# A change to a kernel

A Trainium2 kernel in Tile for eight cores. Each change is traced through the code before it is run; then its result is given, and at the end why.

## The inputs

From the reference program:

~~~python
kernel_name = 'mk_conv_seq_d2_conv_nchw512_r4_034d18'
~~~

The reference program's inputs, by name, type and shape, before any split over the cores:

~~~text
x: bfloat16 [32, 128, 32, 32]
L0_conv_W_theta: bfloat16 [64, 128]
L0_conv_b_theta: bfloat16 [64]
L0_conv_W_phi: bfloat16 [64, 128]
L0_conv_b_phi: bfloat16 [64]
L0_conv_W_fuse: bfloat16 [128, 128]
L0_conv_b_fuse: bfloat16 [128]
L1_conv_gn_w: bfloat16 [128]
L1_conv_gn_b: bfloat16 [128]
L1_conv_q_w: bfloat16 [128, 128]
L1_conv_q_b: bfloat16 [128]
L1_conv_k_w: bfloat16 [128, 128]
L1_conv_k_b: bfloat16 [128]
L1_conv_v_w: bfloat16 [128, 128]
L1_conv_v_b: bfloat16 [128]
L1_conv_p_w: bfloat16 [128, 128]
L1_conv_p_b: bfloat16 [128]
~~~

## The kernel

This version passes the check below.

~~~python
import numpy as np
import concourse.bass as bass
import concourse.tile as tile
from concourse import mybir
from concourse.libnrt import get_dma_mask_from_physical
from concourse.replica_groups import logical_to_physical_core_id
BF = mybir.dt.bfloat16
F32 = mybir.dt.float32
ALU = mybir.AluOpType
ACTF = mybir.ActivationFunctionType
ET = mybir.EngineType
N_CORES = 8
NIMG = 4
C = 128
HW = 1024
NK = HW // 128
EPS = 1e-5
GROUPS = [(0, 3), (3, 3), (6, 2)]
LAST_GROUPS = [(0, 2), (2, 2), (4, 2), (6, 2)]
CHUNKS = {3: 2, 2: 4}
def steps_of(groups):
    return [(g, k, CHUNKS[n]) for g, (_, n) in enumerate(groups) for k in range(0, NK, CHUNKS[n])]
SUM_LO, SUM_HI = 2.0 ** -80, 2.0 ** 80
def input_shard_spec():
    return {"x": (("core_a", "core_b", "hbm"), None, None, None)}
def kernel(tc: tile.TileContext, ins: dict, outs: list) -> None:
    nc = tc.nc
    x = ins["x"]
    out = outs[0]
    xv = x.rearrange("n c h w -> n c (h w)")
    ov = out.rearrange("n c h w -> c n (h w)")
    with (
        tc.tile_pool(name="const", bufs=1) as cp,
        tc.tile_pool(name="xp", bufs=1) as xp,
        tc.tile_pool(name="work", bufs=2) as wp,
        tc.tile_pool(name="pp", bufs=4) as pp,
        tc.tile_pool(name="small", bufs=4) as sp,
        tc.psum_pool(name="ps_s", bufs=2) as ps_s,
        tc.psum_pool(name="ps_o", bufs=2) as ps_o,
        tc.psum_pool(name="ps_m", bufs=2) as ps_m,
    ):
        xs = [xp.tile([C, HW], BF, name=f"x{i}") for i in range(NIMG)]
        def ld(eng, name, shape, src):
            t = cp.tile(shape, BF, name=name)
            eng.dma_start(out=t[:], in_=src)
            return t
        col = lambda ap: ap.rearrange("(p o) -> p o", o=1)
        w_th = ld(nc.sync, "w_th", [64, C], ins["L0_conv_W_theta"][:, :])
        w_ph = ld(nc.scalar, "w_ph", [64, C], ins["L0_conv_W_phi"][:, :])
        for h in range(2):
            nc.sync.dma_start(out=xs[0][:, h * 512:(h + 1) * 512], in_=xv[0][:, h * 512:(h + 1) * 512])
        w_fu = ld(nc.scalar, "w_fu", [C, C], ins["L0_conv_W_fuse"][:, :])
        warm = cp.tile([C, 512], BF, name="warm")
        nc.vector.memset(warm[:], 0.0)
        ident = cp.tile([C, C], BF, name="ident")
        nc.vector.memset(ident[:], 1.0)
        nc.gpsimd.affine_select(out=ident[:], in_=ident[:], compare_op=ALU.is_equal, fill=0.0,
                                base=0, pattern=[[-1, C]], channel_multiplier=1)
        b_th = ld(nc.gpsimd, "b_th", [64, 1], col(ins["L0_conv_b_theta"]))
        b_fu = ld(nc.gpsimd, "b_fu", [C, 1], col(ins["L0_conv_b_fuse"]))
        nc.sync.dma_start(out=xs[1][:], in_=xv[1])
        w_q = ld(nc.sync, "w_q", [C, C], ins["L1_conv_q_w"][:, :])
        w_k = ld(nc.sync, "w_k", [C, C], ins["L1_conv_k_w"][:, :])
        w_v = ld(nc.sync, "w_v", [C, C], ins["L1_conv_v_w"][:, :])
        w_p = ld(nc.sync, "w_p", [C, C], ins["L1_conv_p_w"][:, :])
        gn_w = ld(nc.gpsimd, "gn_w", [C, 1], col(ins["L1_conv_gn_w"]))
        gn_b = ld(nc.gpsimd, "gn_b", [C, 1], col(ins["L1_conv_gn_b"]))
        q_b = ld(nc.gpsimd, "q_b", [C, 1], col(ins["L1_conv_q_b"]))
        v_b = ld(nc.gpsimd, "v_b", [C, 1], col(ins["L1_conv_v_b"]))
        p_b = ld(nc.gpsimd, "p_b", [C, 1], col(ins["L1_conv_p_b"]))
        for i in range(2, NIMG):
            nc.sync.dma_start(out=xs[i][:], in_=xv[i])
        gmat = cp.tile([C, C // 4, 4], F32, name="gmat")
        nc.vector.memset(gmat[:], 0.25)
        nc.gpsimd.affine_select(out=gmat[:], in_=gmat[:], compare_op=ALU.is_ge, fill=0.0,
                                base=0, pattern=[[-4, C // 4], [0, 4]], channel_multiplier=1)
        nc.gpsimd.affine_select(out=gmat[:], in_=gmat[:], compare_op=ALU.is_ge, fill=0.0,
                                base=3, pattern=[[4, C // 4], [0, 4]], channel_multiplier=-1)
        vts = []
        for i in range(3):
            vt = cp.tile([C, NK, C + 1], BF, name=f"vt{i}")
            nc.vector.memset(vt[:, :, C:C + 1], 1.0)
            vts.append(vt)
        ones = cp.tile([C, 1], BF, name="ones")
        nc.vector.memset(ones[:], 1.0)
        mhalf = cp.tile([C, 1], F32, name="mhalf")
        nc.vector.memset(mhalf[:], -0.5)
        gnw_f = cp.tile([C, 1], F32, name="gnw_f")
        gnb_f = cp.tile([C, 1], F32, name="gnb_f")
        bfu_f = cp.tile([C, 1], F32, name="bfu_f")
        def mm(o, l, r, start=True, stop=True, **k):
            return nc.tensor.matmul(o, l, r, start=start, stop=stop, **k)
        def misc(shape, dt=F32):
            return ps_m.tile(shape, dt, name="misc")
        wps = ps_o.tile([C, 512], F32, name="o")
        def busy(n):
            for _ in range(n):
                mm(wps[:, 0:256], warm[:, 0:C], warm[:, 0:256])
        def combined(wl, wr, nm):
            ps = misc([C, C])
            mm(ps[:], wl[:], wr[:])
            t = cp.tile([C, C], BF, name=nm)
            nc.vector.tensor_copy(out=t[:], in_=ps[:])
            return t
        def combined_bias(w, b, nm, add=None):
            ps = misc([C, 1])
            mm(ps[:], w[:], b[:])
            t = cp.tile([C, 1], F32, name=nm)
            if add is None:
                nc.vector.tensor_copy(out=t[:], in_=ps[:])
            else:
                nc.vector.tensor_tensor(out=t[:], in0=ps[:], in1=add[:], op=ALU.add)
            return t
        def transposed(w, nm):
            ps = misc([C, C], BF)
            nc.tensor.transpose(ps[:], w[:], ident[:])
            t = cp.tile([C, C], BF, name=nm)
            nc.vector.tensor_copy(out=t[:], in_=ps[:])
            return t
        L0 = {}
        L1 = {}
        def l1_weights():
            nc.gpsimd.tensor_copy(out=bfu_f[:], in_=b_fu[:])
            nc.gpsimd.tensor_copy(out=gnw_f[:], in_=gn_w[:])
            nc.gpsimd.tensor_copy(out=gnb_f[:], in_=gn_b[:])
            at1 = combined(w_q, w_k, "at1")
            ab1 = combined_bias(w_k, q_b, "ab1")
            wpT = transposed(w_p, "wpT")
            wv1 = combined(w_v, wpT, "wv1")
            bo1 = combined_bias(wpT, v_b, "bo1", add=p_b)
            L1.update(at=at1, ab=ab1, wv=wv1, bo=bo1, scale=float(C) ** -0.5)
        vcnt = [0]
        recips = cp.tile([C, 2 * NIMG, NK], F32, name="recips")
        class Unit:
            def __init__(self, L, layer, i):
                self.L, self.layer, self.i = L, layer, i
                self.groups = LAST_GROUPS if layer == 1 and i == NIMG - 1 else GROUPS
                self.steps = steps_of(self.groups)
                self.vt = vts[vcnt[0] % 3]
                self.n = vcnt[0]
                vcnt[0] += 1
                self.S, self.P, self.O = {}, {}, {}
            def begin(self, src, resid, res):
                self.src, self.resid, self.res = src, resid, res
                self.y = wp.tile([C, HW], BF, name="y", bufs=2)
                self.on = wp.tile([C, NK, C], BF, name="on", bufs=2)
            def prep_y(self, g, act=False):
                q0, n = GROUPS[g]
                sl = slice(q0 * 128, (q0 + n) * 128)
                ps = misc([C, n * 128])
                mm(ps[:], self.L["at"][:], self.src[:, sl])
                if act:
                    nc.scalar.activation(self.y[:, sl], ps[:], ACTF.Identity, bias=self.L["ab"][:, 0:1])
                else:
                    nc.vector.tensor_scalar(out=self.y[:, sl], in0=ps[:],
                                            scalar1=self.L["ab"][:, 0:1], scalar2=None, op0=ALU.add)
            def prep_v(self, h):
                ps = misc([C, 4, C])
                for j in range(4):
                    k = 4 * h + j
                    mm(ps[:, j, :], self.src[:, k * 128:(k + 1) * 128], self.L["wv"][:])
                nc.vector.tensor_copy(out=self.vt[:, 4 * h:4 * h + 4, 0:C], in_=ps[:])
            def scores(self, st):
                g, k0, kn = self.steps[st]
                q0, n = self.groups[g]
                w = n * 128
                s = ps_s.tile([C, 2, 512], F32, name="s")
                for j in range(kn):
                    k = k0 + j
                    o = s[:, j // (kn // 2), (j % (kn // 2)) * w:(j % (kn // 2) + 1) * w]
                    mm(o, self.src[:, k * 128:(k + 1) * 128], self.y[:, q0 * 128:q0 * 128 + w])
                p = pp.tile([C, kn, w], BF, name="p")
                sv = s[:, :, 0:w] if kn == 2 else s[:].rearrange("p a (b w) -> p (a b) w", w=w)
                nc.scalar.activation(p[:], sv, ACTF.Exp, scale=self.L["scale"])
                self.P[st] = p
            def av(self, st):
                g, k0, kn = self.steps[st]
                q0, n = self.groups[g]
                if k0 == 0:
                    self.O[g] = ps_o.tile([C, n, C + 1], F32, name="o")
                p, o = self.P.pop(st), self.O[g]
                for j in range(kn):
                    k = k0 + j
                    for q in range(n):
                        mm(o[:, q, :], p[:, j, q * 128:(q + 1) * 128], self.vt[:, k, :],
                           start=(k == 0 and q == 0), stop=(k == NK - 1), skip_group_check=True)
                if k0 + kn == NK:
                    self.norm(g)
            def norm(self, g):
                q0, n = self.groups[g]
                o = self.O.pop(g)
                r = recips[:, self.n, q0:q0 + n]
                nc.vector.reciprocal(out=r, in_=o[:, :, C])
                nc.vector.tensor_tensor(
                    out=self.on[:, q0:q0 + n, :], in0=o[:, :, 0:C],
                    in1=r.unsqueeze(2).to_broadcast([C, n, C]), op=ALU.mult)
            def post(self, g):
                q0, n = self.groups[g]
                sl = slice(q0 * 128, (q0 + n) * 128)
                t = misc([C, n * 128], BF)
                for q in range(n):
                    nc.tensor.transpose(t[:, q * 128:(q + 1) * 128], self.on[:, q0 + q, :], ident[:])
                nc.vector.scalar_tensor_tensor(
                    out=self.res(g), in0=t[:], scalar=self.L["bo"][:, 0:1], in1=self.resid[:, sl],
                    op0=ALU.add, op1=ALU.add)
                if self.layer == 0:
                    if g == 0:
                        self.st = sp.tile([C, len(self.groups), 6], F32, name="st")
                    nc.vector.bn_stats(out=self.st[:, g, :], in_=self.res(g))
        def group_norm(x1, st):
            mv = sp.tile([C, 2], F32, name="mv")
            nc.vector.bn_aggr(out=mv[:], in_=st[:])
            nc.vector.scalar_tensor_tensor(out=mv[:, 1:2], in0=mv[:, 0:1], scalar=mv[:, 0:1],
                                           in1=mv[:, 1:2], op0=ALU.mult, op1=ALU.add)
            ps = misc([C, 2])
            mm(ps[:], gmat[:].rearrange("p a b -> p (a b)"), mv[:])
            g = sp.tile([C, 2], F32, name="g")
            nc.vector.tensor_copy(out=g[:], in_=ps[:])
            nv = sp.tile([C, 1], F32, name="nv")
            nc.vector.scalar_tensor_tensor(out=nv[:], in0=g[:, 0:1], scalar=g[:, 0:1],
                                           in1=g[:, 1:2], op0=ALU.mult, op1=ALU.subtract)
            rs = sp.tile([C, 1], F32, name="rs")
            nc.vector.tensor_scalar(out=nv[:], in0=nv[:], scalar1=0.0, scalar2=-1.0,
                                    op0=ALU.min, op1=ALU.mult)
            nc.vector.tensor_scalar(out=nv[:], in0=nv[:], scalar1=EPS, scalar2=None, op0=ALU.add)
            nc.gpsimd.tensor_tensor(out=rs[:], in0=nv[:], in1=mhalf[:], op=ALU.pow)
            a = sp.tile([C, 1], F32, name="a")
            nc.vector.tensor_tensor(out=a[:], in0=rs[:], in1=gnw_f[:], op=ALU.mult)
            nb = sp.tile([C, 1], F32, name="nb")
            nc.vector.scalar_tensor_tensor(out=nb[:], in0=g[:, 0:1], scalar=a[:, 0:1],
                                           in1=gnb_f[:], op0=ALU.mult, op1=ALU.subtract)
            h = wp.tile([C, HW], BF, name="h")
            nc.vector.tensor_scalar(out=h[:], in0=x1[:], scalar1=a[:, 0:1], scalar2=nb[:, 0:1],
                                    op0=ALU.mult, op1=ALU.subtract)
            return h
        x1s = [xp.tile([C, HW], BF, name=f"x1_{i}") for i in range(NIMG)]
        WHOLE = NIMG - 2
        PIECES = [(i, 0, HW) for i in range(WHOLE)]
        for i in range(WHOLE, NIMG):
            PIECES += [(i, q0 * 128, n * 128) for q0, n in (LAST_GROUPS if i == NIMG - 1 else GROUPS)]
        gather = [xp.tile([C, N_CORES, w], BF, name=f"ga{j}") for j, (_, _, w) in enumerate(PIECES)]
        flag = cp.tile([1, 1], F32, name="flag")
        flags = cp.tile([1, N_CORES, 1], F32, name="flags")
        def check_sums():
            f = sp.tile([C, 2 * NIMG * NK], F32, name="f")
            ok = sp.tile([C, 2 * NIMG * NK], BF, name="ok")
            rv = recips[:].rearrange("p u q -> p (u q)")
            nc.vector.tensor_scalar(out=f[:], in0=rv, scalar1=1.0 / SUM_HI, scalar2=None, op0=ALU.is_ge)
            nc.vector.scalar_tensor_tensor(out=ok[:], in0=rv, scalar=1.0 / SUM_LO, in1=f[:],
                                           op0=ALU.is_le, op1=ALU.mult)
            ps = misc([1, 2 * NIMG * NK])
            mm(ps[:], ones[:], ok[:])
            nc.vector.tensor_reduce(out=flag[:], in_=ps[:], op=ALU.min, axis=mybir.AxisListType.X)
        with tc.collective(replica_groups=[list(range(N_CORES))],
                           shared_outs=[g[:] for g in gather] + [flags[:]], sems=len(PIECES) + 2) as cc:
            LOCAL, FLAG = len(PIECES), len(PIECES) + 1
            def part(t):
                return lambda g: t[:, GROUPS[g][0] * 128:(GROUPS[g][0] + GROUPS[g][1]) * 128]
            def own(u):
                def at(g):
                    q0, n = u.groups[g]
                    for piece, (pi, c0, w) in enumerate(PIECES):
                        if pi == u.i and c0 <= q0 * 128 < c0 + w:
                            return gather[piece][:, 0, q0 * 128 - c0:(q0 + n) * 128 - c0]
                return at
            def send(piece, out_now=True, in_now=True):
                i, c0, w = PIECES[piece]
                sem = cc.sems[piece]
                for arm in tc.SwitchCoreId([ET.Pool, ET.SP]):
                    rank = arm.logical % 8
                    base = arm.logical - rank
                    node = arm.pa.node_id
                    total, masks = 0, {}
                    dst = logical_to_physical_core_id(base, node)
                    for r in range(1, 8):
                        src = logical_to_physical_core_id(base + r, node)
                        masks[r] = get_dma_mask_from_physical(src, dst)
                        total += masks[r].bit_count()
                    if rank == 0:
                        cc.wait_entry_barrier(synchronizes=[gather[piece][:, 1:8, :]])
                        if in_now:
                            cc.wait_inc(sem, total, acquire=[gather[piece][:, 1:8, :]])
                            nc.sync.dma_start(
                                out=ov.rearrange("c (r i) f -> c r i f", r=8)[:, :, i, c0:c0 + w],
                                in_=gather[piece][:])
                    else:
                        if out_now:
                            cc.remote_dma(gather[piece][:, rank, :], gather[piece][:, 0, :], remote_sem=sem,
                                          pid=dst % 8, routing_id=arm.pa.rid,
                                          dma_engine_mask=masks[rank], local_sem=cc.sems[LOCAL])
                        if in_now and piece == len(PIECES) - 1:
                            cc.wait_inc(cc.sems[LOCAL], len(PIECES) * masks[rank].bit_count(),
                                        acquire_for_writing=[g[:, 0, :] for g in gather],
                                        block_collective=True)
            def deliver(u, g):
                if u.i >= WHOLE:
                    send(PIECES.index((u.i, u.groups[g][0] * 128, u.groups[g][1] * 128)))
                elif g == len(u.groups) - 1:
                    send(u.i)
            order = [(0, 0), (0, 1), (1, 0), (0, 2), (1, 1), (0, 3), (1, 2), (1, 3)]
            l0 = {}
            def prep_pieces(u):
                def first():
                    if u.layer == 0:
                        u.begin(xs[u.i], xs[u.i], part(x1s[u.i]))
                        l0[u.i] = u
                    else:
                        u.begin(group_norm(x1s[u.i], l0[u.i].st), x1s[u.i], own(u))
                return [first, lambda: u.prep_y(0), lambda: u.prep_v(0), lambda: u.prep_v(1),
                        lambda: u.prep_y(1), lambda: u.prep_y(2)]
            units = [Unit(L0 if layer == 0 else L1, layer, i) for layer, i in order]
            u0 = units[0]
            with tc.manual_schedule(engines={ET.PE, ET.DVE, ET.Activation}):
                busy(12)
                wact = sp.tile([C, 1], F32, name="wact")
                nc.scalar.activation(wact[:], warm[:, 0:1], ACTF.Exp)
                L0.update(at=combined(w_th, w_ph, "at0"), bo=bfu_f, scale=0.125)
                busy(1)
                L0.update(ab=combined_bias(w_ph, b_th, "ab0"))
                u0.begin(xs[0], xs[0], part(x1s[0]))
                l0[0] = u0
                u0.prep_y(0, act=True)
                L0["wv"] = transposed(w_fu, "wv0")
                busy(2)
                u0.scores(0)
                u0.prep_v(0)
                u0.scores(1)
                u0.prep_y(1)
                u0.prep_v(1)
                u0.av(0)
                u0.scores(2)
                u0.prep_y(2)
                u0.av(1)
                u0.scores(3)
            pend = []
            for n, u in enumerate(units):
                nxt = units[n + 1] if n + 1 < len(units) else None
                pieces = prep_pieces(nxt) if nxt else []
                if n == 0:
                    pieces.insert(0, l1_weights)
                if nxt is None:
                    at = {}
                elif nxt.layer == 0:
                    at = {3: 2, 4: 1, 5: 2, 6: 1, 7: 1, 8: 9}
                else:
                    at = {1: 1, 4: 1, 5: 2, 6: 1, 7: 1, 8: 9} if n < 6 else {3: 1, 5: 1, 6: 2, 7: 2, 8: 9}
                NS = len(u.steps)
                for st in range(2 if n == 0 else 0, NS):
                    if st + 2 < NS:
                        u.scores(st + 2)
                    elif nxt is not None:
                        nxt.scores(st + 2 - NS)
                    if pend and pend[0][2] <= (n, st):
                        pu, pg, _ = pend.pop(0)
                        pu.post(pg)
                        if pu.layer == 1:
                            deliver(pu, pg)
                    for _ in range(min(at.get(st, 0), len(pieces))):
                        pieces.pop(0)()
                    u.av(st)
                    g, k0, kn = u.steps[st]
                    if k0 + kn == NK:
                        pend.append((u, g, (n, st + 2) if st + 2 < NS else (n + 1, st + 2 - NS)))
            for pu, pg, _ in pend[:-1]:
                pu.post(pg)
                deliver(pu, pg)
            pu, pg, _ = pend[-1]
            pu.post(pg)
            send(len(PIECES) - 1, in_now=False)
            check_sums()
            inc = cc.remote_dma_broadcast_einops(flags[:], flag[:], remote_sem=cc.sems[FLAG],
                                                 repeat="R p c -> S p R c")
            send(len(PIECES) - 1, out_now=False)
            cc.wait_inc(cc.sems[FLAG], inc, acquire=[flags[:]])
        low = sp.tile([1, 1], F32, name="low")
        bad = sp.tile([1, 1], mybir.dt.int32, name="bad")
        nc.vector.tensor_reduce(out=low[:], in_=flags[:].rearrange("p r c -> p (r c)"), op=ALU.min,
                                axis=mybir.AxisListType.X)
        nc.vector.tensor_scalar(out=bad[:], in0=low[:], scalar1=float(C) - 0.5, scalar2=None, op0=ALU.is_lt)
        cond = nc.values_load(bad[:], min_val=0, max_val=1)
        def safe_layer(L, src, resid, dst):
            y = wp.tile([C, HW], BF, name="y", bufs=2)
            vt = vts[0]
            for h in range(2):
                sl = slice(h * 512, (h + 1) * 512)
                ps = misc([C, 512])
                mm(ps[:], L["at"][:], src[:, sl])
                nc.vector.tensor_scalar(out=y[:, sl], in0=ps[:], scalar1=L["ab"][:, 0:1], scalar2=None,
                                        op0=ALU.add)
                ps = misc([C, 4, C])
                for j in range(4):
                    k = 4 * h + j
                    mm(ps[:, j, :], src[:, k * 128:(k + 1) * 128], L["wv"][:])
                nc.vector.tensor_copy(out=vt[:, 4 * h:4 * h + 4, 0:C], in_=ps[:])
            for q in range(NK):
                sl = slice(q * 128, (q + 1) * 128)
                s = ps_s.tile([C, 2, 512], F32, name="s")
                for h in range(2):
                    mm(s[:, h, :], y[:, sl], src[:, h * 512:(h + 1) * 512])
                m = sp.tile([C, 1], F32, name="m")
                nc.vector.tensor_reduce(out=m[:], in_=s[:], op=ALU.max, axis=mybir.AxisListType.XY)
                nc.vector.tensor_scalar(out=m[:], in0=m[:], scalar1=-L["scale"], scalar2=None, op0=ALU.mult)
                p = pp.tile([C, HW], BF, name="p")
                nc.scalar.activation(p[:], s[:].rearrange("p a b -> p (a b)"), ACTF.Exp,
                                     bias=m[:, 0:1], scale=L["scale"])
                t = misc([C, HW], BF)
                for k in range(NK):
                    nc.tensor.transpose(t[:, k * 128:(k + 1) * 128], p[:, k * 128:(k + 1) * 128], ident[:])
                pt = pp.tile([C, HW], BF, name="p")
                nc.vector.tensor_copy(out=pt[:], in_=t[:])
                o = ps_o.tile([C, C + 1], F32, name="o")
                for k in range(NK):
                    mm(o[:], pt[:, k * 128:(k + 1) * 128], vt[:, k, :], start=(k == 0), stop=(k == NK - 1))
                r = sp.tile([C, 1], F32, name="r")
                nc.vector.reciprocal(out=r[:], in_=o[:, C:C + 1])
                on = sp.tile([C, C], BF, name="on1")
                nc.vector.tensor_scalar(out=on[:], in0=o[:, 0:C], scalar1=r[:, 0:1], scalar2=None, op0=ALU.mult)
                t = misc([C, C], BF)
                nc.tensor.transpose(t[:], on[:], ident[:])
                nc.vector.scalar_tensor_tensor(out=dst[:, sl], in0=t[:], scalar=L["bo"][:, 0:1],
                                               in1=resid[:, sl], op0=ALU.add, op1=ALU.add)
        with tc.If(cond != 0, preferred_fallthrough_block=False):
            res = []
            for i in range(NIMG):
                safe_layer(L0, xs[i], xs[i], x1s[i])
                st = sp.tile([C, 2, 6], F32, name="st2")
                for h in range(2):
                    nc.vector.bn_stats(out=st[:, h, :], in_=x1s[i][:, h * 512:(h + 1) * 512])
                res.append(pp.tile([C, HW], BF, name="sres", bufs=NIMG))
                safe_layer(L1, group_norm(x1s[i], st), x1s[i], res[i])
            ga = [wp.tile([C, N_CORES, HW], BF, name="safe", bufs=2) for _ in range(2)]
            with tc.collective(replica_groups=[list(range(N_CORES))],
                               shared_outs=[g[:] for g in ga], sems=2) as cc:
                for i in range(2):
                    inc = cc.remote_dma_broadcast_einops(ga[i][:], res[i][:], remote_sem=cc.sems[i],
                                                         repeat="R p f -> S p R f")
                    cc.wait_inc(cc.sems[i], inc, acquire=[ga[i][:]])
                    nc.sync.dma_start(out=ov.rearrange("c (r i) f -> c r i f", r=8)[:, :, i, :], in_=ga[i][:])
            gb = [wp.tile([C, N_CORES, HW], BF, name="safe", bufs=2) for _ in range(2)]
            with tc.collective(replica_groups=[list(range(N_CORES))],
                               shared_outs=[g[:] for g in gb], sems=2) as cc:
                for i in range(2, 4):
                    inc = cc.remote_dma_broadcast_einops(gb[i - 2][:], res[i][:], remote_sem=cc.sems[i - 2],
                                                         repeat="R p f -> S p R f")
                    cc.wait_inc(cc.sems[i - 2], inc, acquire=[gb[i - 2][:]])
                    nc.sync.dma_start(out=ov.rearrange("c (r i) f -> c r i f", r=8)[:, :, i, :], in_=gb[i - 2][:])
~~~

## The check

Each version is built for the chip and then run in the instruction-level simulator with its race detector on. The run must end, and the outputs must be finite and agree with the reference within bounds. A version can fail by a data race, a semaphore race, a deadlock, NaN or inf, wrong values, a read of memory that it has not written, or a refusal by the build. The simulator fills memory that was never written with NaN and refuses most reads of bytes that still belong to an earlier tile. Tile gives a tile its slot at its first write; tiles of one tag take their slots in the order in which the code first writes them, while other ready work may be reordered; a deadlock over slots is found when the kernel is built.

## Change 1, to the kernel above

~~~diff
--- before.py
+++ after.py
@@ -343,7 +343,7 @@
                 elif nxt.layer == 0:
                     at = {3: 2, 4: 1, 5: 2, 6: 1, 7: 1, 8: 9}
                 else:
-                    at = {1: 1, 4: 1, 5: 2, 6: 1, 7: 1, 8: 9} if n < 6 else {3: 1, 5: 1, 6: 2, 7: 2, 8: 9}
+                    at = {0: 1, 3: 1, 4: 1, 5: 1, 6: 1, 7: 1} if n < 6 else {3: 1, 5: 1, 6: 2, 7: 2, 8: 9}
                 NS = len(u.steps)
                 for st in range(2 if n == 0 else 0, NS):
                     if st + 2 < NS:
~~~

### Trace

1. There is one hunk, in the unit loop. The dict `at` for "next unit is layer 1, n < 6" changes from `{1: 1, 4: 1, 5: 2, 6: 1, 7: 1, 8: 9}` to `{0: 1, 3: 1, 4: 1, 5: 1, 6: 1, 7: 1}`. It moves when the six `prep_pieces` are emitted. These touch `mv`, `g`, `nv`, `rs`, `a`, `nb`, `h`, `y`, the `misc` PSUM tag and `vts`, and they read `x1s[i]` and `l0[i].st`. No shape, semaphore or slot count changes.

2. Which trips use the dict? `order` gives units 0 (0,0), 1 (0,1), 2 (1,0), 3 (0,2), 4 (1,1), 5 (0,3), 6 (1,2), 7 (1,3). The next unit is layer 1 at n = 1, 3, 5 and 6. n = 6 takes the untouched branch, so n = 1, 3 and 5 change.

3. Are all pieces still emitted? The list is `first`, `prep_y(0)`, `prep_v(0)`, `prep_v(1)`, `prep_y(1)`, `prep_y(2)`: six. The new dict sums to 1+1+1+1+1+1 = 6, at steps 0, 3, 4, 5, 6, 7. `GROUPS` gives 4 + 4 + 2 = 10 steps, so all six are out by step 7. The catch-all `8: 9` is not missed.

4. Is `y` ready for the early scores? `nxt.scores(st + 2 - NS)` runs at st = 8 and 9 as scores 0 and 1. Both use group 0, columns 0 to 383 of `y`, written by `prep_y(0)` at step 3. The `vt` columns needed by `av(0)` in the next unit are in place by step 5. This part holds.

5. Could slot rotation break? `y` has two slots, and unit 2's `y` replaces unit 0's. Unit 0's last scores(9) is emitted at (0,7), well before `prep_y(0)` at (1,3). `vts` has three entries; unit 2 takes `vts[2]`, which no earlier unit used. Tag order for `misc` stays the order of the code. No cycle over slots appears.

6. Does `first` have its inputs at step 0? It calls `group_norm(x1s[u.i], l0[u.i].st)`, whose first instruction is `nc.vector.bn_aggr(out=mv[:], in_=st[:])` over all three group rows, and whose last reads all 1024 columns of `x1`. The writers are in `post(g)`: `out=self.res(g)` for columns of `x1s`, and `bn_stats(out=self.st[:, g, :], ...)`.

7. Unit 0's posts by hand. Group 0 ends at step 3, due (0,5). Group 1 ends at step 7, due (0,9). Group 2 ends at step 9; 9 + 2 is not below 10, so it is due (1, 1). The test is `pend[0][2] <= (n, st)`. At (1,0) it is (1,1) <= (1,0), false, so nothing is posted. At (1,1) it is true.

8. Trip n = 1, st = 0: unit 1 issues scores(2), no post occurs, then `at.get(0)` = 1 pops `first` for unit 2, image 0. `bn_aggr` therefore precedes the `bn_stats` for `st[:, 2, :]`, and the `h` instruction precedes the write of `x1s[0]` columns 768 to 1023. Under the old dict `first` ran at st = 1, after the post of that same step.

9. Can scheduling restore the order? Dependencies follow program order: the read comes first, so the later `post(2)` becomes a write after that read and is held behind it. `l0[0].st` is the first `st` tile of its tag, so row 2 has no earlier contents. `x1s[0]` is in a one-slot pool under its own name, and its only other writer is `safe_layer`, far later. Nothing wrote those bytes.

10. Trips n = 3 and n = 5: image 1 is unit 1, whose last group is posted at (2,1), before (3,0). Image 2 is unit 3, posted at (4,1), before (5,0). Both are complete. `gnw_f` and the other `l1_weights` results are emitted during n = 0 at step 3, so they are ready too. The fault is confined to n = 1.

11. The certain failure on every schedule is the read of `st[:, 2, :]` by the first `bn_aggr`, followed by the unwritten tail of `x1s[0]`. With NaN in never-written memory, this would also spread NaN through the statistics, but the cause met first is the read of unwritten bytes. No race precedes it, since the accesses are ordered, only the wrong way round. The forecast is a failure by a read of memory not yet written, with NaN on the way as the alternative label.

Verdict before the run: it reads memory that it has not written, or goes out of bounds (chance of passing: 2 in 100).

### Result

The version read memory that it had not written, or went out of bounds.

~~~text
concourse.bass_interp.WorkerFailure: Worker process crashed during simulation: 1 (exit code 1), 2 (exit code 1), 3 (exit code 1), 4 (exit code 1), 5 (exit code 1), 6 (exit code 1), 8 (exit code 1)
Worker 1 raised RuntimeError: Attempt to read data for sbuf tensor st_359 (id: 72) accessed memory that's partially uninitialized
(The other workers' errors are in this exception's `raised`, and on stderr.)
~~~

## Trying a fix

Step 8 found it. `st_359`, "partially uninitialized", fits the first `st` tile: rows 0 and 1 written, row 2 not, when `bn_aggr` reads it. The key `0: 1` sets it off at n = 1. Only that trip needs `first` at step 1; trips 3 and 5 keep step 0.

~~~diff
--- before.py
+++ after.py
@@ -344,5 +344,5 @@
                     at = {3: 2, 4: 1, 5: 2, 6: 1, 7: 1, 8: 9}
                 else:
-                    at = {0: 1, 3: 1, 4: 1, 5: 1, 6: 1, 7: 1} if n < 6 else {3: 1, 5: 1, 6: 2, 7: 2, 8: 9}
+                    at = {(1 if n == 1 else 0): 1, 3: 1, 4: 1, 5: 1, 6: 1, 7: 1} if n < 6 else {3: 1, 5: 1, 6: 2, 7: 2, 8: 9}
                 NS = len(u.steps)
                 for st in range(2 if n == 0 else 0, NS):
~~~

At (1,1) `post(2)` of unit 0 is emitted before the pieces, so `bn_aggr` and `h` read complete data. The keys stay distinct and still sum to six pieces by step 7. Trips 3 and 5 start `first` one step after their image is complete, at (2,1) and (4,1). The remaining risk is the tighter `misc` rotation on two slots, but each tile there is read soon after it is written and none depends on a later one, so a pass is likely. Chance of passing: 95 in 100.

The patched version passed the check.

The pass confirms that moving `first` back one step on trip n = 1 cures the fault, with no order added beyond the need; the patched version was not run on a chip. It gives up the step-0 start there only. The forecast's "one step after their image is complete" is false: (2,1) to (3,0) and (4,1) to (5,0) are nine steps each. No other place needs mending.

## Why change 1 failed

The rule is that Tile takes dependencies from program order, so it does not itself make a read emitted before the only write of its bytes wait for it. The old `1: 1` was safe because the due post comes before the piece pops within one step.

A chip would be harmed too (not run): by the code's order the statistics take whatever bytes row 2 holds, and `h` reads columns of `x1s[0]` before their first write.

The trace in hindsight. Steps 6 to 8 decided it, and they hold: the due point (1, 1) against a pop at (1,0). The result settles step 11's alternative label: the unwritten read was reported, not NaN.

Step 10 also holds, and the pass bears it out, since the patched version keeps `first` at step 0 for n = 3 and n = 5.

To carry over. When a reschedule moves a consumer earlier in a software-pipelined loop, compute the deferred producer's due point and compare it with the consumer's new step, including which comes first inside one step.
